# A change to a kernel

A Trainium2 kernel in raw Bass. Each change is traced through the code before it is run; then its result is given, and at the end why.

## The inputs

The reference program's inputs, by name, type and shape:

~~~text
L0_attn_x: float32 [2, 1024, 256]
L0_attn_slope_rate: float32 [16, 1, 1]
L0_attn_W_qkvu: float32 [1024, 256]
L0_attn_W_out: float32 [256, 256]
L0_ffn_wg: float32 [8, 256]
L0_ffn_sh_gate: float32 [512, 256]
L0_ffn_sh_up: float32 [512, 256]
L0_ffn_sh_down: float32 [256, 512]
L0_ffn_ex_gate: float32 [8, 512, 256]
L0_ffn_ex_up: float32 [8, 512, 256]
L0_ffn_ex_down: float32 [8, 256, 512]
L0_c: float32 [2, 256]
L0_wmod: float32 [256, 1536]
~~~

## The kernel

This version passes the check below. Parts that the changes do not touch are left out, as marked.

~~~python
import numpy as np
from contextlib import ExitStack
import concourse.bass as bass
from concourse import mybir
P = 128
B, S, D = 2, 1024, 256
KD = D // P
NH, DH = 16, 16
HP = P // DH
NT = B * S // P
NC = S // P
NE, FF, NSH = 8, 512, 8
KF = FF // P
# ... lines 14 to 17 left out
SHARED_AT = NE * SLOT + 4 * NH * P
NG = TOP * NT + NE - 1
ROW = 2 * D + 4
ACC = B * S + P
LN_EPS, RMS_EPS = 1e-5, 1e-6
GT = 4
XPOOL = 3
RT_PICKED, RT_DONE = 17, 35
def build(nc, t):
# ... lines 27 to 29 left out
    with ctx:
        def sb(name, shape, dt=f32):
            return ctx.enter_context(nc.sbuf_tensor(name, shape, dt))
        def sem(name):
            return ctx.enter_context(nc.semaphore(name))
        wx = sb("wx", [P, SHARED_AT + SLOT], bf16)
        att = wx[:, 0:NE * SLOT].bitcast(f32)
        at = [0]
        def in_att(n):
# ... lines 39 to 49 stand in the diff
        kh = [wqkvu[:, b, 0:2 * D].rearrange("p (k n) -> p k n", n=P) for b in range(2)]
        woutg = sb("woutg", [P, B, KD, D])
        kept = sb("kept", [P, KEPT])
        kept_at = dict(zip(KEPT_PARTS, np.cumsum([0, *KEPT_PARTS.values()]).tolist()))
        def keep(name):
            return kept[:, kept_at[name]:kept_at[name] + KEPT_PARTS[name]]
        ident, ones, rev, tok1, dummy = (keep(n) for n in ("ident", "ones", "rev", "tok1", "dummy"))
# ... lines 57 to 65 left out
        dk = sb("dk", [P, NH, DH])
        nsl = sb("nsl", [P, NH + KD])
# ... lines 68 to 70 left out
        mv1 = sb("mv1", [P, NT, 2])
        rs1 = sb("rs1", [P, 3, NT])
        st2 = sb("st2", [P, 2, 6])
        mv2 = sb("mv2", [P, 2, 2])
        rs2 = sb("rs2", [P, 2, 6])
        logit = sb("logit", [P, NT, NE])
        wmod = h2s[:].rearrange("p t d -> p (t d)").bitcast(f32)[:, 0:KD * 6 * D].rearrange("p (k n) -> p k n", k=KD)
        epst = sb("epst", [P, 2])
        tmp = sb("tmp", [P, 11 * 2 * D + D + ROW - 2 * D])
        used = [0]
        def carve(n, dt=f32):
            words = n if dt == f32 else n // 2
            used[0] += words
            return tmp[:, used[0] - words:used[0]] if dt == f32 else tmp[:, used[0] - words:used[0]].bitcast(dt)
        def two(n=D):
# ... lines 86 to 96 stand in the diff
        sg = [carve(FF) for _ in range(2)]
        hf = [carve(FF) for _ in range(2)]
        hs = [carve(2 * FF, bf16) for _ in range(2)]
        yb = [carve(D) for _ in range(2)]
        hsT = [carve(2 * FF, bf16) for _ in range(2)]
        score = wx[:, NE * SLOT:SHARED_AT].bitcast(f32)
        decay = score[:, 0:NH * P].rearrange("p (h n) -> p h n", h=NH)
        sd = score[:, NH * P:2 * NH * P].rearrange("p (j h n) -> p j h n", j=4, h=4)
        def stage(x, q):
            if isinstance(x, int):
                at_ = (x + 1) * SLOT + 2 * q * PIECE
                return wx[:, at_:at_ + 2 * PIECE].bitcast(f32)
            return wx[:].bitcast(f32)[:, bass.ds((x + 1) * (SLOT // 2) + q * PIECE, PIECE)]
        early_stage = qT.rearrange("p k n -> p (k n)")
        rt = wqkvu[:].rearrange("p k n -> p (k n)")
# ... lines 112 to 118 left out
        lm, ex, pr, eq, pick, m1, m2, pr2, pos = (route3() for _ in range(9))
        gbw = [rt[:, i * D:(i + 1) * D] for i in range(2)]
        mx, sm, rsm, p1, f1, p2, f2, den, rden = (route(NT) for _ in range(9))
# ... lines 122 to 129 left out
        wrow = sb("wrow", [P, B, NG])
        zer = sb("zer", [P, 2])
        dst_i = sb("dst_i", [P, NG], u32)
        ustrict = sb("ustrict", [P, P], bf16)
        onesb = sb("onesb", [P, P], bf16)
        jt = sb("jt", [1, NG])
        cbc = h2s[:].rearrange("p t d -> p (t d)").bitcast(f32)[:, KD * 6 * D:KD * (6 * D + B * P)].rearrange(
# ... lines 137 to 147 stand in the diff
        early = sd.rearrange("p j h n -> p (j h n)").rearrange("p (a b c n) -> p a b c n", a=2, b=B, c=2)
        sgn, mag = early[:, 0], early[:, 1]
        def half(bank, at, n=P):
# ... lines 151 to 157 stand in the diff
        s = {n: sem("s_" + n) for n in names}
        s_xg = [sem(f"s_xg{i}") for i in range(2)]
        s_x = [sem(f"s_xin{g}") for g in range(NT // GT)]
# ... lines 161 to 166 stand in the diff
                c, b = (c - 1, 1) if b == 0 else (c, 0)
            elif k == 2:
                c = c - 1
            if isinstance(c, int) and not (0 <= c < NC):
                return None
            return 2 * c + b, c + NC * b, b
        def steps(eng, step, ahead=None):
# ... lines 174 to 176 left out
            with eng.Fori(2, NC) as c:
# ... lines 178 to 183 left out
        def wait(eng, name, value):
            if not isinstance(value, int) or value > 0:
                eng.wait_ge(s[name] if isinstance(name, str) else name, value)
        def loop(eng, count, body):
            body(0)
            with eng.Fori(1, count) as i:
                body(i)
        def cols(tile):
            return bass.ts(tile, P)
# ... lines 193 to 195 left out
        def attention_over(e):
            e.wait_ge(s["le"], NT)
            e.wait_ge(s["lo"], NT)
            e.wait_ge(s["kvv"], KD * NT)
        def pipeline(eng, step, between=None, begin=-1):
# ... lines 201 to 205 left out
            with eng.Fori(LO, MID, 2) as f:
# ... lines 207 to 233 left out
        def _(e):
            e.dma_start(wmod[:], t["wmod"]).then_inc(s["mod"], 16)
            xin = t["x"].rearrange("(t p) d -> p t d", p=P)
            for g in range(NT // GT):
                e.dma_start(xres[:, GT * g:GT * (g + 1), :], xin[:, GT * g:GT * (g + 1), :]).then_inc(s_x[g], 16)
            e.dma_start(wqkvu[:], t["wqkvu"]).then_inc(s["w"], 16)
# ... lines 240 to 248 left out
            for j in range(0, NG, per):
                m = min(per, NG - j)
                e.dma_start(rows[:, j:j + m, :], zeros[:, 0:m * ROW // 2].rearrange("p (j d) -> p j d", j=m)).then_inc(s["fill"], 16)
                nfill += 16
            e.dma_start(t["acc"][B * S:ACC, :], zeros[:, 0:D].bitcast(f32)).then_inc(s["fill"], 16)
            e.wait_ge(s["fill"], nfill + 16)
            def step(c, b):
                me = late(c, b, 0)
                if me is None:
                    return
                n, tile, _ = me
                if isinstance(c, int) and n == 0:
                    e.wait_ge(s["qe"], 2 * KD * NT // GT)
                    e.wait_ge(s["z0"], 2)
                wait(e, "sg", 4 * n - 4)
                for h in range(HP):
                    rows = slice(h * DH, (h + 1) * DH)
                    e.dma_start(qbd[b][rows, :, h, :], qT[rows, :, cols(tile)]).then_inc(s_qb[b], 16)
# ... lines 267 to 272 left out
            def load_rows(g, p, routed):
                if routed:
# ... lines 275 to 279 left out
                    e.dma_start(xg[p].bitcast(u32).unsqueeze(1),
                                t["xg"].rearrange("(j p) d -> p j d", p=P)[:, bass.ds(row, 1), :]).then_inc(s_xg[p], 16)
                else:
                    if isinstance(g, int) and g < 2:
                        e.wait_ge(s["lo"], g + 1)
                        e.wait_ge(s["tp"], NT)
                    wait(e, "xe", g - 1)
                    e.dma_start(xg[p][:, 0:2 * D].unsqueeze(1), h2s[:, bass.ds(place(g, p), 1), 0:2 * D]).then_inc(s_xg[p], 16)
            def store_shared(g, p):
                wait(e, "ye", g + 1)
                e.dma_start(t["acc"][0:B * S, :].rearrange("(t p) d -> p t d", p=P)[:, bass.ds(place(g, p), 1), :],
# ... lines 291 to 293 left out
            e.wait_ge(s["kh"], NT)
            e.wait_ge(s["qd"], NT)
            e.wait_ge(s["y"], NT)
            e.wait_ge(s["sg"], 4 * NT)
            load_expert(0)
            load_expert(1)
            e.wait_ge(s["lo"], NT)
# ... lines 301 to 311 left out
            for g, done in ((0, None), (1, None), (2, 4), (3, 3), (4, 2), (5, 1)):
                load_rows(NT + g, g % 2, True)
                if done:
                    store_shared(NT - done, done % 2)
            end = NF - (NF - NT) % 2
            with e.Fori(NT + 6, end, 2) as g:
# ... lines 318 to 320 left out
                load_rows(g, g % 2, True)
            e.wait_ge(s["acc"], 16 * NG)
            for i in range(2):
                half_rows = slice(i * S, (i + 1) * S)
                e.dma_start(t["out"][half_rows, :], t["acc"][half_rows, :]).then_inc(s["out"], 16)
            e.wait_ge(s["out"], 32)
        @block.gpsimd
# ... lines 328 to 335 stand in the diff
                at_ = SHARED_AT
                e.tensor_tensor(wx[:, at_ + weights(q, 1):at_ + weights(q, 1) + PIECE],
                                early_stage[:, q * PIECE:(q + 1) * PIECE],
# ... lines 339 to 359 stand in the diff
                    e.tensor_tensor(xn2[:, p], xn2[:, p], modr[:, p, 2], ALU.mult).then_inc(s["ha"], 1)
                    wait(e, "ha", n + 1)
                    wait(e, "tb", n - 1)
                    wait(e, "hi", n - 1)
                    e.tensor_tensor(h2[:, p], xn2[:, p], modr[:, p, 1], ALU.add).then_inc(s["h2"], 1)
                    wait(e, "hi", n + 1)
                    wait(e, "h2", n + 1)
                    e.tensor_tensor(h2s[:, bass.ds(tile, 1), D:2 * D], h2[:, p:p + 1, :],
                                    h2s[:, bass.ds(tile, 1), 0:D], ALU.subtract).then_inc(s["lo"], 1)
# ... lines 369 to 371 left out
            def split_low(x):
# ... lines 373 to 376 left out
                e.tensor_tensor(wx[:, at_ + weights(q, 1):at_ + weights(q, 1) + PIECE], stage(x, q),
                                wx[:, at_ + weights(q, 0):at_ + weights(q, 0) + PIECE], ALU.subtract).then_inc(s["cvp"], 1)
            def dispatch(which, tiles):
                for n in tiles:
                    e.indirect_dma_start(t["xg"], bass.IndirectOffsetOnAxis(ap=(idx1, idx2)[which][:, n:n + 1], axis=0),
# ... lines 382 to 387 left out
            e.tensor_copy(h2s[:, :, 2 * D:ROW].bitcast(f32), pool_w2).then_inc(s["mt2"], 1)
# ... lines 389 to 392 left out
            for g in range(NG):
# ... lines 394 to 397 left out
                e.indirect_dma_start(t["acc"], bass.IndirectOffsetOnAxis(ap=dst_i[:, g:g + 1], axis=0),
                                     yb[g % 2], None, compute_op=ALU.add).then_inc(s["acc"], 16)
        @block.scalar
        def _(e):
# ... lines 402 to 406 left out
            e.activation(cs[:], cT[:], ACT.Silu).then_inc(s["a0"], 1)
            e.wait_ge(s["v0"], 6)
            e.wait_ge(s["v1"], 2)
            for h in range(NH):
                e.activation(decay[:, h, :], lag[:, :], ACT.Exp, scale=nsl[:, h:h + 1]).then_inc(s["a1"], 1)
            for k in range(KD):
                e.activation(dq[:, k, :], posn[:, 0:P], ACT.Exp, scale=nsl[:, NH + k:NH + k + 1])
# ... lines 414 to 426 stand in the diff
                    g = i + NT // GT // B * b
                    e.wait_ge(s["tp"], GT * (B * i + b) + GT)
                    for k in range(KD):
                        ins = e.activation(hT[:, k, bass.ts(g, GT * P)], ps[:, 6 * b + k, :], ACT.Identity,
                                           scale=modc[:, 1, k, b:b + 1], bias=modc[:, 0, k, b:b + 1])
                    ins.then_inc(s["he"], 1)
            e.wait_ge(s["wl"], NPIECE)
            with e.Fori(0, NT // GT // B) as i:
# ... lines 435 to 468 stand in the diff
                    e.activation(h2s[:, bass.ds(tile, 1), 0:D], h2[:, p:p + 1, :], ACT.Copy).then_inc(s["hi"], 1)
                if (me := late(c, b, 1)) is not None:
                    n, tile, p = me
                    wait(e, "mv2", n + 1)
                    e.activation(rs2[:, p, 2:3], mv2[:, p, 1:2], ACT.Sqrt, bias=epst[:, 0:1]).then_inc(s["sd2"], 1)
                if (me := late(c, b, 2)) is not None:
                    n, tile, p = me
                    wait(e, "tb", n + 1)
                    wait(e, "lg", n - 1)
# ... lines 478 to 483 stand in the diff
                e.activation(wx[:, bass.ds(x * SLOT + weights(q, 0), PIECE)], stage(x, q), ACT.Copy).then_inc(s["cva"], 1)
            def step(f, p, routed=None):
                if (y := tile_at(f, 2, p, routed)) and y[2]:
                    g, q, _ = y
                    wait(e, "ht", g - NT + 1)
                    if not isinstance(g, int) or g >= NT + 2:
                        wait(e, "yd", g - 1)
                    e.activation(hsT[q], ps[:, 5, :].bitcast(bf16), ACT.Copy).then_inc(s["he2"], 1)
                if (y := tile_at(f, 2, p, routed)) and y[2]:
                    g, q, _ = y
                    wait(e, "meta0", g - NT + 1)
                    if not isinstance(g, int) or g >= NT + 2:
                        wait(e, "ye", g - 1)
                    e.activation(gbw[q].unsqueeze(1), modr[:, 0, 3:4, :], ACT.Copy,
                                 scale=wrow[:, 0, bass.ds(g - NT, 1)]).then_inc(s["gw"], 1)
                if (y := tile_at(f, 0, p, routed)):
                    g, q, _ = y
# ... lines 501 to 503 left out
                    e.activation(sg[q], ps[:, 1 + 2 * q, :], ACT.Silu).then_inc(s["sl"], 1)
                    if shared and q == 1:
                        split_high((g - 1) // 2, 2)
                    elif shared and not (isinstance(g, int) and g == 0):
# ... lines 508 to 510 left out
                    if isinstance(g, int) and g == 0:
                        e.wait_ge(s["a"], NT)
                    e.activation(hs[q][:, 0:FF], hf[q], ACT.Copy).then_inc(s["hi2"], 1)
                    if shared and q == 0 and not (isinstance(g, int) and g == 0):
# ... lines 515 to 530 left out
        def _(e):
            e.memset(epst[:, 0:1], LN_EPS).then_inc(s["v1"], 1)
            e.memset(epst[:, 1:2], RMS_EPS).then_inc(s["v1"], 1)
            e.wait_ge(s["c"], 32)
            e.tensor_copy(identb[:], ident[:]).then_inc(s["v0"], 1)
            e.tensor_copy(onesb[:], ones[:]).then_inc(s["v0"], 1)
            e.tensor_scalar(ustrict[:], lag, 1.0, None, ALU.is_ge).then_inc(s["v0"], 1)
            e.tensor_scalar(nsl[:, 0:NH], slr[:, :], -1.0, None, ALU.mult).then_inc(s["v0"], 1)
            e.tensor_scalar(nsl[:, NH:NH + KD], slc[:, :], -1.0, None, ALU.mult).then_inc(s["v0"], 1)
            e.tensor_scalar(npos[:, :], posn[:, P:P + 1], -1.0, None, ALU.mult).then_inc(s["v0"], 1)
# ... lines 541 to 543 left out
            pm = half(6, 0, 2 * KD * B).rearrange("p (a k b) -> p a k b", a=2, k=KD)
            e.tensor_copy(modc[:, 0], pm[:, 0])
            e.tensor_scalar(modc[:, 1], pm[:, 1], 1.0, None, ALU.add).then_inc(s["mc"], 1)
            for g in range(NT // GT):
                e.wait_ge(s_x[g], 16)
                for i in range(GT * g, GT * (g + 1)):
                    e.bn_stats(st1[:, i, :], xres[:, i, :]).then_inc(s["st"], 1)
            e.wait_ge(s["st"], NT)
            for i in range(NT):
                e.bn_aggr(mv1[:, i, :], st1[:, i, :]).then_inc(s["mv"], 1)
            e.wait_ge(s["sdv"], 1)
            e.reciprocal(rs1[:, 1, :], rs1[:, 0, :]).then_inc(s["rs"], 1)
            e.wait_ge(s["rs"], 1)
            e.scalar_tensor_tensor(out=rs1[:, 2, :], in0=mv1[:, :, 0], scalar=-1.0, in1=rs1[:, 1, :],
                                   op0=ALU.mult, op1=ALU.mult).then_inc(s["nm"], 1)
            e.wait_ge(s["nm"], 1)
            def normalise(i):
                for b in range(B):
# ... lines 562 to 569 stand in the diff
            for b in range(B):
                src = ps[:, 2 + 2 * b:4 + 2 * b, :].rearrange("p a (c n) -> p (a c) n", c=2)
                e.tensor_copy(modr[:, b, 1:2, :], src[:, 1:2])
                e.tensor_scalar(modr[:, b, 2:3, :], src[:, 2:3], 1.0, None, ALU.add).then_inc(s["vm"], 1)
                for j in (0, 3):
                    e.tensor_scalar(sgn[:, b, j // 3, :], src[:, j], 0.0, 2.0, ALU.is_ge, ALU.mult).then_inc(s["va"], 1)
                    e.wait_ge(s["va"], 2 * b + j // 3 + 1)
                    e.scalar_tensor_tensor(out=mag[:, b, j // 3, :], in0=sgn[:, b, j // 3, :], scalar=-1.0,
                                           in1=src[:, j], op0=ALU.add, op1=ALU.mult).then_inc(s["vb"], 1)
            e.wait_ge(s["vb"], 2 * B)
            e.tensor_scalar(mag, mag, 0.25, None, ALU.max).then_inc(s["vb"], 1)
            e.wait_ge(s["vb"], 2 * B + 1)
            for b in range(B):
                for j in (0, 3):
                    e.scalar_tensor_tensor(out=modr[:, b, j, :], in0=sgn[:, b, j // 3, :], scalar=-1.0,
                                           in1=mag[:, b, j // 3, :], op0=ALU.add, op1=ALU.mult).then_inc(s["vm"], 1)
            e.wait_ge(s["vm"], 3 * B)
            e.wait_ge(s["w"], 32)
            for b in range(B):
# ... lines 589 to 628 stand in the diff
                    wait(e, "nm2", m - 1)
                if me is not None:
# ... lines 631 to 646 stand in the diff
                        e.scalar_tensor_tensor(out=kv[:, p, k, :], in0=kv[:, p, k, :], scalar=bdec[:, k:k + 1],
                                               in1=um[:, k, :], op0=ALU.mult, op1=ALU.add).then_inc(s["kvv"], 1)
                if pr is not None:
                    wait(e, "nm2", m + 1)
                    wait(e, "h2", m - 1)
                    e.tensor_scalar(xn2[:, q:q + 1, :], xres[:, bass.ds(mt, 1), :], rs2[:, q, 3:4], rs2[:, q, 4:5],
                                    ALU.mult, ALU.add).then_inc(s["xn2"], 1)
            count = [0]
            def link(ins):
                ins.then_inc(s["rt"], 1)
# ... lines 657 to 660 left out
            def routing():
                revb = rev[:, :].unsqueeze(1).to_broadcast([P, NT, NE])
                yield link(e.tensor_reduce(mx, logit[:], AX.X, ALU.max))
                yield link(e.tensor_tensor(lm, logit[:], over(mx), ALU.subtract))
                e.wait_ge(s["rex"], 1)
                yield link(e.tensor_reduce(sm, ex, AX.X, ALU.add))
                yield link(e.reciprocal(rsm, sm))
                yield link(e.tensor_tensor(pr, ex, over(rsm), ALU.mult))
                def first_largest(probs, largest, mark, onehot):
                    yield link(e.tensor_reduce(largest, probs, AX.X, ALU.max))
                    yield link(e.tensor_tensor(eq, probs, over(largest), ALU.is_equal))
                    yield link(e.tensor_tensor(pick, eq, revb, ALU.mult))
                    yield link(e.tensor_reduce(mark, pick, AX.X, ALU.max))
                    yield link(e.tensor_tensor(onehot, revb, over(mark), ALU.is_equal))
                yield from first_largest(pr, p1, f1, m1)
                yield link(e.scalar_tensor_tensor(out=pr2, in0=m1, scalar=-2.0, in1=pr, op0=ALU.mult, op1=ALU.add))
# ... lines 677 to 679 left out
                yield link(e.reciprocal(rden, den))
                meta = h2s[:, :, 2 * D:ROW].bitcast(f32)
                e.tensor_tensor(meta[:, :, 0], p1, rden, ALU.mult)
                e.tensor_copy(meta[:, :, 1], tok1[:])
                e.tensor_tensor(pool_w2[:, :, 0], p2, rden, ALU.mult)
                yield link(e.tensor_copy(pool_w2[:, :, 1], tok1[:]))
                e.wait_ge(s["rp"], 1)
                yield link(e.tensor_scalar(tiles_i, half(5, NT * NE, NE), float(P - 1), None, ALU.add))
                yield link(e.tensor_scalar(tiles_s, tiles_i, 7, None, ALU.arith_shift_right))
                yield link(e.tensor_copy(tiles_f, tiles_s))
                yield link(e.tensor_tensor_scan(tiles_end, ones[:, 0:NE], tiles_f, 0.0, ALU.mult, ALU.add))
# ... lines 691 to 706 left out
            def split_low(x, q):
                wait(e, "cvd", NPIECE * x)
                e.wait_ge(s["cva"], NPIECE * x + q + 1)
                if q == 1:
                    wait(e, "cvp", min(x, XPOOL) if isinstance(x, int) else XPOOL)
                e.tensor_tensor(wx[:, bass.ds(x * SLOT + weights(q, 1), PIECE)], stage(x, q),
                                wx[:, bass.ds(x * SLOT + weights(q, 0), PIECE)], ALU.subtract).then_inc(
                                    s["cvd"], 2 if q == 1 and isinstance(x, int) and x < XPOOL else 1)
            def take_rows(f, p, routed):
                if (y := tile_at(f, -1, p, routed)):
                    g, q, _ = y
                    wait(e, "xt", g + 1)
                    wait(e, "u2", g - 1)
                    e.tensor_copy(xT[q].bitcast(u32), ps[:, 0, 0:D].bitcast(u32)).then_inc(s["xe"], 1)
                if (y := tile_at(f, -1, p, routed)) and y[2]:
                    g, q, _ = y
# ... lines 723 to 726 left out
                    e.tensor_scalar(zer[:, 0:1], m[:, 1:2], 0.0, dummy[:, 0:1], ALU.is_equal, ALU.mult).then_inc(s["ge"], 1)
                    e.tensor_scalar(wrow[:, 1, j], m[:, 1:2], float(S), m[:, 0:1], ALU.is_gt, ALU.mult).then_inc(s["ge"], 1)
# ... lines 729 to 732 left out
            def step(f, p, routed=None):
                if not late_rows(f):
                    take_rows(f, p, routed)
                if (y := tile_at(f, 1, p, routed)):
                    g, q, _ = y
                    wait(e, "hi2", g + 1)
                    e.tensor_tensor(hs[q][:, FF:2 * FF], hf[q], hs[q][:, 0:FF], ALU.subtract).then_inc(s["lo2"], 1)
                if (y := tile_at(f, 0, p, routed)):
                    g, q, _ = y
# ... lines 742 to 746 left out
                    e.tensor_tensor(hf[q], ps[:, 2 + 2 * q, :], sg[q], ALU.mult).then_inc(s["hh"], 1)
# ... lines 748 to 751 left out
                if (y := tile_at(f, 3, p, routed)):
                    g, q, _ = y
                    if y[2]:
                        r = g - NT
                        wait(e, "gw", r + 1)
                        e.scalar_tensor_tensor(out=gbw[q].unsqueeze(1), in0=modr[:, 1, 3:4, :], scalar=wrow[:, 1, bass.ds(r, 1)],
                                               in1=gbw[q].unsqueeze(1), op0=ALU.mult, op1=ALU.add).then_inc(s["gy"], 1)
# ... lines 759 to 764 left out
                        e.tensor_tensor(yb[q], ps[:, 6 + q, 0:D], gbw[q], ALU.mult).then_inc(s["ye"], 1)
                    else:
                        wait(e, s_st[q], 8 * (g - q))
                        wait(e, "yd", g + 1)
                        if isinstance(g, int) and g == 0:
                            e.wait_ge(s["h2"], NT)
                        e.tensor_tensor(yb[q], ps[:, 6 + q, 0:D], modr[:, q, 3, :], ALU.mult).then_inc(s["gy"], 1)
                        wait(e, "gy", g + 1)
                        e.tensor_tensor(yb[q].unsqueeze(1), yb[q].unsqueeze(1), xres[:, bass.ds(place(g, q), 1), :],
# ... lines 774 to 776 left out
            def ahead():
                e.wait_ge(s["u"], NT)
                e.wait_ge(s["in_"], NT)
                e.wait_ge(s["kvv"], KD * NT)
# ... lines 781 to 787 left out
            def extra(f):
                for _ in range(share[f]):
# ... lines 790 to 795 left out
        def _(e):
            e.wait_ge(s["a0"], 1)
            e.wait_ge(s["mod"], 16)
            for a in range(2):
                for k in range(KD):
                    for kk in range(KD):
                        ins = e.matmul(half(6, (a * KD + k) * B, B), wmod[:, kk, (a * KD + k) * P:(a * KD + k + 1) * P],
                                       cs[:, kk, :], start=kk == 0, stop=kk == KD - 1)
            ins.then_inc(s["mr"], 1)
            e.wait_ge(s["ccb"], 1)
            for b in range(B):
                for a in range(2):
                    for kk in range(KD):
                        ins = e.matmul(ps[:, 2 + 2 * b + a, :], cbc[:, kk, b, :],
                                       wmod[:, kk, 2 * D + 512 * a:2 * D + 512 * (a + 1)], start=kk == 0, stop=kk == KD - 1)
            ins.then_inc(s["mr"], 1)
            def turn(i):
                for b in range(B):
                    for j in range(GT):
                        n = GT * (B * i + b) + j
                        e.wait_ge(s["xn"], n + 1)
# ... lines 817 to 823 stand in the diff
            loop(e, NT // GT // B, turn)
            e.wait_ge(s["w"], 32)
            e.wait_ge(s["he"], NT // GT)
            e.wait_ge(s["vm"], 3 * B)
# ... lines 828 to 847 stand in the diff
                if j == 0:
                    wait(e, s_qb[p], 16 * HP * (tile - NC * p + 1))
                k = j // 2
                e.matmul(ps[:, 2 + j % 2, :], kh[p][:, k, :],
                         qbd[p][:, k, 4 * (j % 2):4 * (j % 2) + 4, :].rearrange("p h n -> p (h n)"),
# ... lines 853 to 870 stand in the diff
                if me is not None:
                    n, tile, p = me
# ... lines 873 to 879 stand in the diff
                    for k in range(KD):
# ... lines 881 to 904 stand in the diff
                    wait(e, "le", m2)
                    for k in range(KD):
                        ins = e.transpose(half(4, k * P), h2[:, q2, k * P:(k + 1) * P], ident[:])
                    ins.then_inc(s["tb"], 1)
                if me is not None:
                    wait(e, "kd", n + 1)
                    wait(e, "umm", n)
                    for k in range(KD):
# ... lines 913 to 919 stand in the diff
                    wait(e, "hte", m2 + 1)
                    for k in range(KD):
                        ins = e.matmul(half(4, D), h2T[:, q2, k, :], wg[:, k, :], start=k == 0, stop=k == KD - 1)
                    ins.then_inc(s["lg"], 1)
            def turn_rows(g, p, routed):
                wait(e, s_xg[p], 8 * (g - p) + 16)
                wait(e, "xe", g)
                for m in range(4):
                    ins = e.transpose(ps[:, 0, 0:D].bitcast(bf16)[:, m * P:(m + 1) * P], xg[p][:, m * P:(m + 1) * P], identb[:])
                ins.then_inc(s["xt"], 1)
            def slot(g, routed):
# ... lines 931 to 937 stand in the diff
                for part, name, free in ((0, "g", "sl"), (1, "u2", "hh")):
                    wait(e, free, g - 1)
                    n = 0
                    if not routed:
                        for m in range(KF):
                            for n in range(3 * KD):
                                k, (a, w) = n // 3, PASSES[n % 3]
                                off = at_ + weights(part, w) + k * FF + m * P
                                ins = e.matmul(half(1 + 2 * p + part, m * P), wx[:, off:off + P],
                                               xT[p][:, (2 * a + k) * P:(2 * a + k + 1) * P],
                                               start=n == 0, stop=n == 3 * KD - 1)
                        ins.then_inc(s[name], 1)
                        continue
                    for k in range(KD):
                        for a, w in PASSES:
                            ins = e.matmul(ps[:, 1 + 2 * p + part, :], xT[p][:, (2 * a + k) * P:(2 * a + k + 1) * P],
                                           wx[:, bass.ds(at_ + weights(part, w) + k * FF, FF)],
                                           start=n == 0, stop=n == 3 * KD - 1)
                            n += 1
                    ins.then_inc(s[name], 1)
            def turn_inner(g, p):
                wait(e, "lo2", g + 1)
                wait(e, "he2", g - NT)
                for m in range(2 * KF):
                    ins = e.transpose(ps[:, 5, :].bitcast(bf16)[:, m * P:(m + 1) * P], hs[p][:, m * P:(m + 1) * P], identb[:])
                ins.then_inc(s["ht"], 1)
            def down(g, p, routed):
# ... lines 965 to 972 left out
                for k in range(KF):
                    for a, w in PASSES:
                        ins = e.matmul(ps[:, 6 + p, 0:D], inner[:, (KF * a + k) * P:(KF * a + k + 1) * P],
                                       wx[:, bass.ds(at_ + weights(2, w) + k * D, D)],
                                       start=n == 0, stop=n == 3 * KF - 1)
                        n += 1
                ins.then_inc(s["yd"], 1)
# ... lines 980 to 994 left out
            def rank(f):
# ... lines 996 to 1002 left out
                for k in range(NT):
                    ins = e.matmul(half(5, NT * NE, NE), onesb[:], picked[:, k * NE:(k + 1) * NE],
                                   start=False, stop=k == NT - 1, skip_group_check=True)
                ins.then_inc(s["rp"], 1)
            def ahead():
                e.wait_ge(s["vr"], 3 * NT)
                e.wait_ge(s["kd"], NT)
                e.wait_ge(s["sdm"], 4 * NT)
# ... lines 1011 to 1014 left out
            e.wait_ge(s["x1"], NT)
# ... lines 1016 to 1018 left out
def constants():
# ... lines 1020 to 1022 left out
    return dict(
# ... lines 1024 to 1027 left out
        ident=np.eye(P, dtype=f),
        ones=np.ones((P, P), f),
# ... lines 1030 to 1034 left out
def layout(i):
# ... lines 1036 to 1038 left out
    a = dict(
# ... lines 1040 to 1044 left out
        wqkvu=rows(i["L0_attn_W_qkvu"].T),
# ... lines 1046 to 1059 left out
def kernel(**inputs):
# ... lines 1061 to 1066 left out
    t["xg"] = nc.dram_tensor("dispatched", [NG * P, ROW // 2], mybir.dt.uint32).ap()
# ... lines 1068 to 1072 left out
~~~

## The check

Each version is built for the chip and then run in the instruction-level simulator with its race detector on. The run must end, and the outputs must be finite and agree with the reference within bounds. A version can fail by a data race, a semaphore race, a deadlock, NaN or inf, wrong values, a read of memory that it has not written, or a refusal by the build. The simulator fills memory that was never written with NaN and refuses most reads of bytes that still belong to an earlier tile.

## Change 1, to the kernel above

~~~diff
--- before.py
+++ after.py
@@ -39,11 +39,12 @@
             at[0] += n
             return att[:, at[0] - n:at[0]]
         qT = in_att(KD * B * S).rearrange("p (k n) -> p k n", k=KD)
-        uT = in_att(KD * B * S).rearrange("p (k n) -> p k n", k=KD)
         khT = in_att(2 * KD * B * S).rearrange("p (k n) -> p k n", k=2 * KD)
         kT, hT = khT[:, 0:KD], khT[:, KD:2 * KD]
         qbd = [in_att(KD * HP * P).rearrange("p (k h n) -> p k h n", k=KD, h=HP) for _ in range(2)]
-        vbd = [in_att(NH * P).rearrange("p (h n) -> p h n", h=NH) for _ in range(2)]
+        sp = in_att(NH * P).bitcast(bf16).rearrange("p (a j h n) -> p a j h n", a=2, j=4, h=4)
+        utok = in_att(2 * D).rearrange("p (a n) -> p a n", a=2)
+        vp = in_att(2 * D).bitcast(bf16).rearrange("p (a b n) -> p a b n", a=2, b=2)
         xres = sb("xres", [P, NT, D])
         h2s = sb("h2s", [P, NT, ROW], bf16)
         wqkvu = sb("wqkvu", [P, KD, 4 * D])
@@ -86,11 +87,11 @@
             return carve(2 * n).rearrange("p (a n) -> p a n", a=2)
         def two_t():
             return carve(2 * D).rearrange("p (a k n) -> p a k n", a=2, k=KD)
-        xn = two()
-        carve(ROW - 2 * D)
+        xn = tmp[:, 0:4 * D].rearrange("p (a n) -> p a n", a=4)
+        carve(ROW)
         kdec, vtok, qdec, kv = two(), two(), two_t(), two_t()
         um = carve(D).rearrange("p (k n) -> p k n", k=KD)
-        oT, sq, yT, xn2, h2, h2T = two_t(), two_t(), two_t(), two(), two(), two_t()
+        ytok, sq, yT, xn2, h2, h2T = two(), two(), two_t(), two(), two(), two_t()
         used[0] = 0
         xg = [carve(ROW, bf16) for _ in range(2)]
         xT = [carve(2 * D, bf16) for _ in range(2)]
@@ -137,11 +138,6 @@
             "p (k b n) -> p k b n", k=KD, b=B)
         wout = h2s[:].rearrange("p t d -> p (t d)").bitcast(f32)[:, KD * (6 * D + B * P):KD * (7 * D + B * P)].rearrange(
             "p (k n) -> p k n", k=KD)
-        def diag_ap(t_, k):
-            flat = t_.rearrange("p h n -> p (h n)")
-            n0 = k * HP * P
-            part = flat[:, n0:n0 + HP * P]
-            return bass.AP(part.tensor, part.offset, [part.ap[0], [P + DH, HP], [1, DH]])
         ps = ctx.enter_context(nc.psum_tensor("ps", [P, 8, 512], f32))
         tabs = h2T.rearrange("p a k n -> p (a k n)")
         lag, causal, posn = tabs[:, 0:P], tabs[:, P:2 * P], tabs[:, 2 * P:3 * P + 1]
@@ -151,7 +147,7 @@
             return ps[:, bank, at:at + n]
         names = ("w c0 c mod z0 z1 lz v0 a0 v1 a1 v2 p2 v3 mc mr vm va st mv sdv rs nm xn tp he "
                  "qkp kh qkr qe ue "
-                 "vp vr vb kp kd qd s sdm sg oe u umm kvv in_ sq y a r0 r x1 bs mv2 sd2 rc2 nm2 xn2 ha h h2 hi lo "
+                 "vp vr vb vl kp kd qd yt yte sh slo s sdm sg oe u umm kvv in_ sq y a r0 r x1 bs mv2 sd2 rc2 nm2 xn2 ha h h2 hi lo "
                  "tb hte lg le out cc ccb ge "
                  "cva cvd cvp fill ws wh wl rt rex rp sc1 sc2 mt2 "
                  "xt xe g u2 sl hh hi2 lo2 ht he2 yd ye acc gw gy meta0").split()
@@ -161,6 +157,7 @@
         s_st = [sem(f"s_st{i}") for i in range(2)]
         s_ld = [sem(f"s_ld{q}") for q in range(NPIECE)]
         s_qb = [sem(f"s_qb{i}") for i in range(2)]
+        PASSES = ((0, 0), (0, 1), (1, 0))
         block = ctx.enter_context(nc.Block())
         def late(c, b, k):
             if k == 1:
@@ -328,8 +325,6 @@
         def _(e):
             for b in range(2):
                 e.memset(qbd[b], 0.0).then_inc(s["z0"], 1)
-            for b in range(2):
-                e.memset(vbd[b], 0.0).then_inc(s["z1"], 1)
             e.memset(kv, 0.0).then_inc(s["z1"], 1)
             for q in range(NPIECE):
                 e.wait_ge(s["wh"], q + 1)
@@ -339,21 +334,15 @@
                                 wx[:, at_ + weights(q, 0):at_ + weights(q, 0) + PIECE], ALU.subtract).then_inc(s["wl"], 1)
             def step(c, b):
                 if (me := late(c, b, 0)) is not None:
-                    n, tile, _ = me
+                    n, tile, p = me
                     if isinstance(c, int) and n == 0:
                         e.wait_ge(s["qe"], 2 * KD * NT // GT)
-                        e.wait_ge(s["ue"], KD * NT // GT)
                         e.wait_ge(s["p2"], 1)
                     wait(e, "sg", 4 * n - 4)
                     e.tensor_copy(kh[b], khT[:, :, cols(tile)]).then_inc(s["kh"], 1)
                     e.tensor_tensor(qdec[:, b], qT[:, :, cols(tile)], dq[:, :, :], ALU.mult).then_inc(s["qd"], 1)
-                if (me := late(c, b, 1)) is not None:
-                    n, tile, p = me
-                    wait(e, "oe", n + 1)
-                    if isinstance(c, int) and n == 0:
-                        e.wait_ge(s["ue"], KD * NT // GT)
-                    wait(e, "a", n - 1)
-                    e.tensor_tensor(yT[:, p], oT[:, p], uT[:, :, cols(tile)], ALU.mult).then_inc(s["y"], 1)
+                    wait(e, "vr", 3 * n + 2)
+                    e.tensor_tensor(vp[:, p, 1], vtok[:, p, :], vp[:, p, 0], ALU.subtract).then_inc(s["vl"], 1)
                 if (me := late(c, b, 2)) is not None:
                     n, tile, p = me
                     wait(e, "xn2", n + 1)
@@ -414,13 +403,13 @@
                 e.activation(bdec[:, k:k + 1], posn[:, P - 1:P], ACT.Exp, scale=nsl[:, NH + k:NH + k + 1]).then_inc(s["a1"], 1)
             e.activation(dk[:, :, :], slr.unsqueeze(2).to_broadcast([P, NH, DH]), ACT.Exp,
                          scale=npos[:, 0:1]).then_inc(s["p2"], 1)
+            e.wait_ge(s["mv"], NT)
+            e.activation(rs1[:, 0, :], mv1[:, :, 1], ACT.Sqrt, bias=epst[:, 0:1]).then_inc(s["sdv"], 1)
             e.wait_ge(s["ws"], 16 * NPIECE)
             for q in range(NPIECE):
                 at_ = SHARED_AT
                 e.activation(wx[:, at_ + weights(q, 0):at_ + weights(q, 0) + PIECE],
                              early_stage[:, q * PIECE:(q + 1) * PIECE], ACT.Copy).then_inc(s["wh"], 1)
-            e.wait_ge(s["mv"], NT)
-            e.activation(rs1[:, 0, :], mv1[:, :, 1], ACT.Sqrt, bias=epst[:, 0:1]).then_inc(s["sdv"], 1)
             e.wait_ge(s["mc"], 1)
             with e.Fori(0, NT // GT // B) as i:
                 for b in range(B):
@@ -435,34 +424,41 @@
                 for b in range(B):
                     g = i + NT // GT // B * b
                     for j in range(2 * KD):
-                        e.wait_ge(s["qkp"], 3 * KD * (B * i + b) + j + 1)
+                        e.wait_ge(s["qkp"], 2 * KD * (B * i + b) + j + 1)
                         dst = (qT, kT)[j // KD]
                         e.activation(dst[:, j % KD, bass.ts(g, GT * P)], ps[:, j, :], ACT.Silu).then_inc(s["qe"], 1)
-            e.wait_ge(s["z1"], 3)
+            e.wait_ge(s["z1"], 1)
             def step_attention(c, b):
-                if (me := late(c, b, 1)) is not None:
-                    n, tile, p = me
-                    wait(e, "sg", 4 * n + 4)
-                    wait(e, "y", n - 1)
-                    wait(e, "sq", n - 1)
-                    e.activation(oT[:, p], half(5, 0, D).rearrange("p (k n) -> p k n", k=KD), ACT.Copy).then_inc(s["oe"], 1)
+                if (pr := late(c, b, 1)) is not None:
+                    m, _, q = pr
+                    wait(e, "sg", 4 * m + 4)
+                    wait(e, "sq", m - 1)
+                    wait(e, "r0", m - 1)
+                    e.activation(sq[:, q], half(5, 0, D), ACT.Square, accum_out=rs2[:, q, 5:6]).then_inc(s["sq"], 1)
+                def high(me, j):
+                    if me is not None:
+                        n = me[0]
+                        wait(e, "sdm", 4 * n + j + 1)
+                        wait(e, "sg", 4 * n + j - 3)
+                        e.activation(sp[:, 0, j], sd[:, j], ACT.Copy).then_inc(s["sh"], 1)
                 if (me := late(c, b, 0)) is not None:
                     n, tile, p = me
                     wait(e, "vp", n + 1)
                     wait(e, "sg", 4 * n - 4)
-                    diag = vbd[p].rearrange("p h n -> p (h n)")[:, 0:NH * P].rearrange(
-                        "p (k r) -> p k r", k=KD)
                     e.activation(vtok[:, p, :], half(0, 0, D), ACT.Copy).then_inc(s["vr"], 1)
-                    for k in range(KD):
-                        dst = diag_ap(vbd[p], k)
-                        e.activation(dst, half(0, k * P).rearrange("p (h n) -> p h n", h=HP), ACT.Copy).then_inc(s["vr"], 1)
-                if (me := late(c, b, 1)) is not None:
-                    n, tile, p = me
-                    wait(e, "oe", n + 1)
-                    wait(e, "a", n - 1)
-                    e.activation(sq[:, p], oT[:, p], ACT.Square).then_inc(s["sq"], 1)
-                    wait(e, "a", n + 1)
-                    e.activation(rs2[:, p, 0:1], ps[:, 7, D:D + 1], ACT.Sqrt, scale=1.0 / D, bias=epst[:, 1:2]).then_inc(s["r0"], 1)
+                    e.activation(vp[:, p, 0], half(0, 0, D), ACT.Copy).then_inc(s["vr"], 1)
+                    wait(e, "y", n - 1)
+                    e.activation(utok[:, p], half(0, D, D), ACT.Copy).then_inc(s["vr"], 1)
+                me = late(c, b, 0)
+                high(me, 0)
+                if pr is not None:
+                    wait(e, "yt", m + 1)
+                    wait(e, "a", m - 1)
+                    e.activation(yT[:, q], half(5, D, D).rearrange("p (k n) -> p k n", k=KD), ACT.Copy).then_inc(s["yte"], 1)
+                    wait(e, "sq", m + 1)
+                    e.activation(rs2[:, q, 0:1], rs2[:, q, 5:6], ACT.Sqrt, scale=1.0 / D, bias=epst[:, 1:2]).then_inc(s["r0"], 1)
+                high(me, 1)
+                high(me, 2)
                 if (me := late(c, b, 2)) is not None:
                     n, tile, p = me
                     wait(e, "h2", n + 1)
@@ -478,6 +474,7 @@
                     e.activation(h2T[:, p], half(4, 0, D).rearrange("p (k n) -> p k n", k=KD), ACT.Copy).then_inc(s["hte"], 1)
                     wait(e, "lg", n + 1)
                     e.activation(logit[:, bass.ds(tile, 1), :], half(4, D, NE).unsqueeze(1), ACT.Copy).then_inc(s["le"], 1)
+                high(late(c, b, 0), 3)
             def split_high(x, q):
                 wait(e, "cvd", NPIECE * x)
                 e.wait_ge(s_ld[q], 16 * x + 16)
@@ -562,8 +559,8 @@
                     for j in range(GT):
                         n = GT * (B * i + b) + j
                         tile = GT * (i + NT // GT // B * b) + j
-                        wait(e, "tp", n - 1)
-                        e.tensor_scalar(xn[:, j % 2:j % 2 + 1, :], xres[:, bass.ds(tile, 1), :], rs1[:, 1, bass.ds(tile, 1)],
+                        wait(e, "tp", n - 3)
+                        e.tensor_scalar(xn[:, j:j + 1, :], xres[:, bass.ds(tile, 1), :], rs1[:, 1, bass.ds(tile, 1)],
                                         rs1[:, 2, bass.ds(tile, 1)], ALU.mult, ALU.add).then_inc(s["xn"], 1)
             loop(e, NT // GT // B, normalise)
             e.wait_ge(s["mr"], 2)
@@ -589,40 +586,45 @@
                 e.tensor_tensor(woutg[:, b], wout, modr[:, b, 0:1, :].to_broadcast([P, KD, D]), ALU.mult).then_inc(s["v3"], 1)
             e.wait_ge(s["a1"], NH)
             e.tensor_tensor(decay, decay, causal[:, :].unsqueeze(1).to_broadcast([P, NH, P]), ALU.mult).then_inc(s["lz"], 1)
-            with e.Fori(0, NT // GT // B) as i:
-                for b in range(B):
-                    g = i + NT // GT // B * b
-                    for k in range(KD):
-                        e.wait_ge(s["qkp"], 3 * KD * (B * i + b) + 2 * KD + k + 1)
-                        e.tensor_copy(uT[:, k, bass.ts(g, GT * P)], ps[:, 2 * KD + k, :]).then_inc(s["ue"], 1)
             e.wait_ge(s["lz"], 1)
             e.wait_ge(s["p2"], 1)
-            e.wait_ge(s["z1"], 3)
+            e.wait_ge(s["z1"], 1)
             def scores(n, j):
                 wait(e, "s", 4 * n + j + 1)
-                wait(e, "sg", 4 * n + j - 3)
+                wait(e, "slo", 4 * n + j - 3)
                 e.tensor_tensor(sd[:, j], ps[:, 2 + j % 2, :].rearrange("p (h n) -> p h n", h=4),
                                 decay[:, 4 * j:4 * j + 4, :], ALU.mult).then_inc(s["sdm"], 1)
+            def low(n, j):
+                wait(e, "sh", 4 * n + j + 1)
+                e.tensor_tensor(sp[:, 1, j], sd[:, j], sp[:, 0, j], ALU.subtract).then_inc(s["slo"], 1)
             def step_attention(c, b):
                 me, pr = late(c, b, 0), late(c, b, 1)
+                if pr is not None:
+                    m, mt, q = pr
+                    wait(e, "sg", 4 * m + 4)
+                    wait(e, "vr", 3 * m + 3)
+                    wait(e, "yt", m - 1)
+                    e.tensor_tensor(ytok[:, q], half(5, 0, D), utok[:, q], ALU.mult).then_inc(s["y"], 1)
                 if me is not None:
                     n, tile, p = me
                     wait(e, "kp", n + 1)
-                    wait(e, "sg", 4 * n - 4)
+                    wait(e, "u", n - 1)
                     e.tensor_tensor(kdec[:, p, :], half(1, 0, D), dk[:].rearrange("p h d -> p (h d)"), ALU.mult).then_inc(s["kd"], 1)
                     scores(n, 0)
                     scores(n, 1)
+                    low(n, 0)
                 if pr is not None:
-                    m, mt, q = pr
                     wait(e, "r0", m + 1)
                     e.reciprocal(rs2[:, q, 1:2], rs2[:, q, 0:1]).then_inc(s["r"], 1)
                     wait(e, "r", m + 1)
+                    wait(e, "a", m + 1)
                     e.scalar_tensor_tensor(out=xres[:, bass.ds(mt, 1), :], in0=half(7, 0, D).unsqueeze(1), scalar=rs2[:, q, 1:2],
                                            in1=xres[:, bass.ds(mt, 1), :], op0=ALU.mult, op1=ALU.add).then_inc(s["x1"], 1)
                 if pr is not None:
                     wait(e, "x1", m + 1)
                 if me is not None:
                     scores(n, 2)
+                    low(n, 1)
                 if pr is not None:
                     e.bn_stats(st2[:, q, :], xres[:, bass.ds(mt, 1), :]).then_inc(s["bs"], 1)
                     wait(e, "bs", m + 1)
@@ -631,16 +633,18 @@
                     scores(n, 3)
                 if pr is not None:
                     e.bn_aggr(mv2[:, q, :], st2[:, q, :]).then_inc(s["mv2"], 1)
-                    wait(e, "sd2", m + 1)
-                    e.reciprocal(rs2[:, q, 3:4], rs2[:, q, 2:3]).then_inc(s["rc2"], 1)
                 if me is not None:
+                    low(n, 2)
                     wait(e, "u", n + 1)
                     e.tensor_tensor(um, half(6, 0, D).rearrange("p (k n) -> p k n", k=KD), headm[:], ALU.mult).then_inc(s["umm"], 1)
                 if pr is not None:
+                    wait(e, "sd2", m + 1)
+                    e.reciprocal(rs2[:, q, 3:4], rs2[:, q, 2:3]).then_inc(s["rc2"], 1)
                     wait(e, "rc2", m + 1)
                     e.scalar_tensor_tensor(out=rs2[:, q, 4:5], in0=mv2[:, q, 0:1], scalar=-1.0, in1=rs2[:, q, 3:4],
                                            op0=ALU.mult, op1=ALU.mult).then_inc(s["nm2"], 1)
                 if me is not None:
+                    low(n, 3)
                     wait(e, "umm", n + 1)
                     wait(e, "in_", n + 1)
                     for k in range(KD):
@@ -817,7 +821,7 @@
                         if j == 0:
                             wait(e, "he", B * i + b - 1)
                         for k in range(KD):
-                            ins = e.transpose(half(6 * b + k, j * P), xn[:, j % 2, k * P:(k + 1) * P], ident[:])
+                            ins = e.transpose(half(6 * b + k, j * P), xn[:, j, k * P:(k + 1) * P], ident[:])
                         ins.then_inc(s["tp"], 1)
             e.wait_ge(s["c"], 32)
             e.wait_ge(s["mc"], 1)
@@ -828,20 +832,16 @@
             def project(i):
                 for b in range(B):
                     g = i + NT // GT // B * b
-                    for j in range(3 * KD):
+                    for j in range(2 * KD):
                         done = B * i + b
-                        if j < 2 * KD:
-                            wait(e, "qe", 2 * KD * done - 2 * KD + j + 1 if not isinstance(done, int) or done else 0)
-                        else:
-                            wait(e, "ue", KD * done - KD + (j - 2 * KD) + 1 if not isinstance(done, int) or done else 0)
-                        col = j * P if j < 2 * KD else 3 * D + (j - 2 * KD) * P
+                        if not isinstance(done, int) or done:
+                            e.wait_ge(s["qe"], 2 * KD * done - 2 * KD + j + 1)
                         for kk in range(KD):
-                            ins = e.matmul(ps[:, j, :], wqkvu[:, kk, col:col + P], hT[:, kk, bass.ts(g, GT * P)],
+                            ins = e.matmul(ps[:, j, :], wqkvu[:, kk, j * P:(j + 1) * P], hT[:, kk, bass.ts(g, GT * P)],
                                            start=kk == 0, stop=kk == KD - 1)
                         ins.then_inc(s["qkp"], 1)
             loop(e, NT // GT // B, project)
             e.wait_ge(s["qe"], 2 * KD * NT // GT)
-            e.wait_ge(s["ue"], KD * NT // GT)
             e.wait_ge(s["v3"], B)
             def qk(n, tile, p, j):
                 wait(e, "sdm", 4 * n + j - 1)
@@ -853,18 +853,19 @@
                          start=True, stop=True).then_inc(s["s"], 1)
             def inter(n, p, k):
                 if k == 0:
-                    wait(e, "oe", n)
+                    wait(e, "sq", n)
+                    wait(e, "y", n)
                     wait(e, "qd", n + 1)
                     wait(e, "kvv", KD * (n - 1))
-                ins = e.matmul(half(5, k * P), kv[:, p, k, :], qdec[:, p, k, :], start=True, stop=False)
+                ins = e.matmul(half(5, k * P), qdec[:, p, k, :], kv[:, p, k, :], start=True, stop=False, skip_group_check=True)
                 if k == 1:
                     ins.then_inc(s["in_"], 1)
             def values(n, p, j):
-                wait(e, "sdm", 4 * n + j + 1)
-                k = j // 2
-                for h in range(4):
-                    ins = e.matmul(half(5, k * P), vbd[p][:, 4 * j + h, :], sd[:, j, h, :],
-                                   start=False, stop=j % 2 == 1 and h == 3)
+                wait(e, "slo", 4 * n + j + 1)
+                for h in range(4 * j, 4 * j + 4):
+                    for i, (a, v) in enumerate(PASSES):
+                        ins = e.matmul(half(5, h * DH, DH), sp[:, a, j, h % 4, :], vp[:, p, v, h * DH:(h + 1) * DH],
+                                       start=False, stop=i == 2, skip_group_check=True)
                 ins.then_inc(s["sg"], 1)
             def step_attention(c, b):
                 me, pr, pp = late(c, b, 0), late(c, b, 1), late(c, b, 2)
@@ -873,7 +874,7 @@
                     wait(e, "vr", 3 * n)
                     wait(e, "kh", n + 1)
                     for kk in range(KD):
-                        ins = e.matmul(half(0, 0, D), kh[p][:, KD + kk, :], wqkvu[:, kk, 2 * D:3 * D],
+                        ins = e.matmul(ps[:, 0, :], kh[p][:, KD + kk, :], wqkvu[:, kk, 2 * D:4 * D],
                                        start=kk == 0, stop=kk == KD - 1)
                     ins.then_inc(s["vp"], 1)
                     wait(e, "kd", n)
@@ -881,24 +882,29 @@
                         ins = e.transpose(half(1, k * P), kh[p][:, k, :], ident[:])
                     ins.then_inc(s["kp"], 1)
                     qk(n, tile, p, 0)
-                    qk(n, tile, p, 1)
                 if pr is not None:
                     m, mt, q = pr
-                    wait(e, "sq", m + 1)
                     wait(e, "y", m + 1)
+                    wait(e, "yte", m)
+                    for k in range(KD):
+                        ins = e.transpose(half(5, D + k * P), ytok[:, q, k * P:(k + 1) * P], ident[:])
+                    ins.then_inc(s["yt"], 1)
+                if me is not None:
+                    qk(n, tile, p, 1)
+                    inter(n, p, 0)
+                    inter(n, p, 1)
+                if pr is not None:
+                    wait(e, "yte", m + 1)
                     wait(e, "x1", m)
-                    for k in range(KD):
-                        e.matmul(half(7, D), sq[:, q, k, :], ones[:], start=k == 0, stop=k == KD - 1)
                     for k in range(KD):
                         ins = e.matmul(half(7, 0, D), yT[:, q, k, :], woutg[:, q, k, :], start=k == 0, stop=k == KD - 1)
                     ins.then_inc(s["a"], 1)
                 if me is not None:
-                    inter(n, p, 0)
-                    wait(e, "vr", 3 * n + 3)
+                    qk(n, tile, p, 2)
+                    wait(e, "vl", n + 1)
                     values(n, p, 0)
-                    qk(n, tile, p, 2)
+                    qk(n, tile, p, 3)
                     values(n, p, 1)
-                    qk(n, tile, p, 3)
                 if pp is not None:
                     m2, _, q2 = pp
                     wait(e, "h2", m2 + 1)
@@ -913,7 +919,6 @@
                         ins = e.matmul(half(6, k * P), kdec[:, p, k * P:(k + 1) * P], vtok[:, p, k * P:(k + 1) * P],
                                        start=True, stop=True)
                     ins.then_inc(s["u"], 1)
-                    inter(n, p, 1)
                     values(n, p, 2)
                     values(n, p, 3)
                 if pp is not None:
@@ -931,7 +936,6 @@
                 if not routed:
                     return SHARED_AT
                 return e.value_load(slot_of[0:1, bass.ds(g - NT, 1)], min_val=0, max_val=(NE - 1) * SLOT)
-            PASSES = ((0, 0), (0, 1), (1, 0))
             def gate_up(g, p, routed):
                 at_ = slot(g, routed)
                 wait(e, "xe", g + 1)
~~~

### Trace

1. Hunks, in the diff's order.
- att carving: `uT` and `vbd` go; `sp`, `utok`, `vp` come.
- tmp carving: `xn` becomes four slots; `oT` becomes `ytok`.
- `diag_ap` goes. Semaphores vl, yt, yte, sh, slo are added. `PASSES` moves up.
- Pool: the `vbd` memsets go (z1 ends at 1), the `ue` waits and `yT` product go, and the `vp` low half comes.
- ACT: `sdv` moves up; qkp is counted by 2*KD; the attention step is rewritten with `high`.
- DVE: `xn` uses slot j; the `uT` copies go; `low` and `ytok` come.
- PE: the projection has 2*KD parts; `inter`, `values` and the step order change (banks 0, 5, 7).

2. Space. Removed: uT with KD*B*S = 4096 words and two vbd of 2048, so 8192. Added: sp 2048, utok 512, vp 512, so 3072. att shrinks. In tmp, xn was 512 words plus ROW-2*D = 4. Now `carve(ROW)` takes 516 words, and `xn` views words 0 to 1023. Words 516 to 1023 overlap kdec and the first 508 - 512 < 0 words of vtok, that is, kdec only. kdec is first written in attention, after transposes that PE issues behind `turn`. This closes.

3. `xn` slots. DVE now waits `tp` n-3 before writing slot j = n % 4. For n=4 it waits for tp 1, which is tile 0's transpose, the previous user of slot 0. For n=15 it waits for 12, tile 11. Four slots match.

4. Projection. PE's increments are 2*KD = 4 per group, and ACT waits `2 * KD * (B * i + b) + j + 1`: group 0 has 1..4, the last of 4 groups 13..16. The reuse wait on qe for done=1, j=0 is 1, which is ACT's read of that bank. The counts agree. z1 is incremented once, by the `kv` memset, and waited for at 1.

5. vr, utok and vp. ACT increments vr three times per tile (vtok, vp high, utok). Pool waits `3 * n + 2`, so vtok and vp high are written before the subtraction. PE waits `vl` n+1 before `values`. vp[p] is rewritten only after `sg` 4n-4, tile n-2's last values. utok[p] waits y n-1, tile n-2's reader. These close.

6. sp and sd. `high(me, j)` waits `sdm` 4n+j+1 and sg 4n+j-3, so the previous tile's values j have read sp[:, :, j]. `scores` waits slo 4n+j-3, so the previous low has read sd[:, j]. `low` waits sh 4n+j+1 and also follows the sg wait through `high`. No slot is overwritten early.

7. Does bank 5 keep the inter-chunk sum? `inter` starts columns 0:128 and then 128:256, both with `start=True`, back to back; `values` follows with start=False. The Trainium skill's PSUM page says that a first matmul clears the written bits of the whole 2 KiB bank on its quadrants. The second `inter` therefore clears the bits over 0:128, and the first `values` matmul of each head 0 to 7 overwrites the kv part. The removed order finished values 0 and 1 before `inter(n, p, 1)`. From the chunk where kv is nonzero, those eight heads lose their state term. This is a wrong-value fault if the run gets that far.

8. Bank 5 between engines. DVE's ytok product and ACT's Square both wait only for `sg` 4m+4 and may read the bank together; `inter` waits sq and y but not yte, while ACT may still be reading half(5, D). The Trainium skill's PSUM page counts two engines on one bank and quadrant as a collision, even at disjoint columns or for two reads. This is a possible conflict that depends on timing and on whether the simulator checks banks.

9. Can the new chain of waits run? Trip n=0: there is no pr and no pp. PE issues vp, kp, qk 0, qk 1, inter, qk 2, then values 0, which wait for slo 1. DVE does scores 0, 1, low 0 (sh 1 from ACT's `high(me, 0)`). ACT then does high 1 and 2. DVE's scores 2, low 1, scores 3, low 2 follow. With no pp, ACT reaches `high(late(c, b, 0), 3)` at once, sh becomes 4, low 3 makes slo 4, and values 3 ends. Trip n=0 runs.

10. Trip n=1: pr is m=0. PE's transposes wait for y 1, then ACT copies yT (yte 1) after high 0, PE makes `a`, ACT makes r0, DVE makes x1 and goes on to scores 2. On ACT, high 1 and 2 come after r0, and need sdm 6 and 7. PE's qk 2 follows `a`. No cycle appears here.

11. Trip n=2: now `late(c, b, 2)` gives m2=0, since it takes c-1 with the same b. ACT's order at the end of the step is: hi, sd2, hte, `wait(e, "lg", n + 1)` with its n=0 (lg 1), the logit copy, and only then `high(late(c, b, 0), 3)`, which raises sh from 11 to 12.

12. PE's order in the same trip: values 0, qk 3, values 1, the tb transposes, u, `values(n, p, 2)`, `values(n, p, 3)`, then the second `if pp is not None:` block with `wait(e, "hte", m2 + 1)` and the lg matmuls. `values(2, p, 3)` first waits slo 4*2+3+1 = 12.

13. Who makes slo 12? Only DVE's `low(2, 3)`, which waits sh 12. Could sh 12 come from anything else? `high` is its only incrementer, four per tile; before the last `high` of this trip sh is 4+4+3 = 11. Could lg 1 come earlier? The first lg increment belongs to m2=0, in this very trip, behind values 3 on PE.

14. So ACT waits for lg 1, which PE issues only after slo 12, which DVE raises only after sh 12, which ACT raises only after lg 1. PE's early start of weight loads does not help: the wait on slo stands in PE's stream ahead of the lg matmuls, and the skill says that matmuls keep program order. The cycle lies wholly in printed lines and holds on every schedule.

15. Ranking: the three-engine cycle at tile 2 is certain and stops the run before outputs exist. The cleared bits of bank 5 would give wrong values only in a run that ends. The bank overlap between engines is possible from tile 1 on, but is uncertain. The forecast is a hang in the attention pipeline.

Verdict before the run: it deadlocks (chance of passing: 3 in 100).

### Result

The version failed with a data race.

~~~text
PsumBankConflict: PSUM bank conflict (core 0): DVE READ(ps) and the earlier Activation READ(ps) both use PSUM bank 5, partitions 0-31, and nothing orders them: the earlier instruction is Activation instruction #62 and engine DVE is only synchronized with Activation instructions through #61.
Prior Instruction I-1136 : ACT Activation wait:S[s_sg]>=4 out=[dt.float32@tmp_set+3332:[[5892, 128], [1, 256]], dt.float32@rs2_set+5:[[12, 128], [1, 1]]] in=[dt.float32@ps_set+2560:[[4096, 128], [1, 256]], 0, 1, 0] func=ActivationFunctionType.Square  update:S[s_sq]++1
Current Instruction I-1887 : DVE TensorTensor wait:S[s_vr]>=3 out=[dt.float32@tmp_set+2820:[[5892, 128], [1, 256]]] in=[dt.float32@ps_set+2560:[[4096, 128], [1, 256]], dt.float32@wx_set+18432:[[31744, 128], [1, 256]]] op=AluOpType.mult  update:S[s_y]++1
~~~

## Trying a fix

Step 8 found it: I-1136 is ACT's `Square`, I-1887 DVE's `ytok` product, whose `vr` wait for 3 reaches Activation #61, not #62. DVE must wait for `sq`, and `inter` for `yte`. The faults of steps 7 and 14 are mended too.

~~~diff
--- before.py
+++ after.py
@@ -468,4 +468,5 @@
                     wait(e, "mv2", n + 1)
                     e.activation(rs2[:, p, 2:3], mv2[:, p, 1:2], ACT.Sqrt, bias=epst[:, 0:1]).then_inc(s["sd2"], 1)
+                high(late(c, b, 0), 3)
                 if (me := late(c, b, 2)) is not None:
                     n, tile, p = me
@@ -475,5 +476,4 @@
                     wait(e, "lg", n + 1)
                     e.activation(logit[:, bass.ds(tile, 1), :], half(4, D, NE).unsqueeze(1), ACT.Copy).then_inc(s["le"], 1)
-                high(late(c, b, 0), 3)
             def split_high(x, q):
                 wait(e, "cvd", NPIECE * x)
@@ -605,4 +605,5 @@
                     wait(e, "vr", 3 * m + 3)
                     wait(e, "yt", m - 1)
+                    wait(e, "sq", m + 1)
                     e.tensor_tensor(ytok[:, q], half(5, 0, D), utok[:, q], ALU.mult).then_inc(s["y"], 1)
                 if me is not None:
@@ -855,4 +856,5 @@
                 if k == 0:
                     wait(e, "sq", n)
+                    wait(e, "yte", n)
                     wait(e, "y", n)
                     wait(e, "qd", n + 1)
@@ -893,5 +895,4 @@
                     qk(n, tile, p, 1)
                     inter(n, p, 0)
-                    inter(n, p, 1)
                 if pr is not None:
                     wait(e, "yte", m + 1)
@@ -920,4 +921,5 @@
                                        start=True, stop=True)
                     ins.then_inc(s["u"], 1)
+                    inter(n, p, 1)
                     values(n, p, 2)
                     values(n, p, 3)
~~~

Square, product, transposes, `yT` copy and `inter` now take bank 5 in turn. ACT's last `high` follows `sd2`, so `slo` no longer depends on `lg`. The second `inter` comes after values 0 and 1, so its bit clear loses no sum; `in_` still precedes the wait for it. The added waits close no cycle in the printed order. Left-out lines of the expert pipeline remain the main risk. Chance of passing: 77 in 100.

The patched version passed the check.

The pass confirms that the patched version meets the check, but no hunk was tested alone, and it was not run on a chip. It cures the fault. "`vr` wait for 3 reaches Activation #61" is false: `vr` 3 is tile 0's `utok` copy, and four `high` copies follow it before Square. "DVE must wait" is too strong; Square could wait for `y` instead, if the transposes into bank 5 then wait for `sq`. `inter` gives up its overlap with the `yT` copy.

## Why change 1 failed

The message and the Trainium skill's PSUM page give the rule: two engines that use one bank and quadrant at the same time collide, two reads included, and the check reports the pair when nothing orders it. In its attention step, the original kernel let only ACT read bank 5, into `oT`. On a chip the run could go wrong: the skill reports the error and mostly wrong data for overlapping ScalarE and VectorE reads. Whether they overlap here is not run.

The trace in hindsight. Step 8 found the exact pair, then called it a conflict "that depends on timing and on whether the simulator checks banks". That was assumed. The check lists data races, and the reported test is whether anything orders the two, not whether they overlap. Its "both wait only for `sg` 4m+4" is inexact, since each has further waits, but none of them orders the pair. Step 8 also left out the transposes into `half(5, D + k * P)`, which wait for `y` while Square may be reading.

Step 15 then ranked the tile 2 cycle first as certain. The traced cycle holds on the printed lines, but the pair belongs to tile 0 and is issued in trip n=1, before trip n=2. Comparing the trips in steps 10 and 11 would have put the conflict first.

The cycle (steps 11 to 14) and the cleared bits of step 7 are shown by neither run. The patched version has neither, nor step 8's overlap of `inter` with the `yT` copy, so its pass does not show what each would have done alone.

To carry over. When a change makes a second engine read or write a PSUM bank in the same quadrant, look for a wait, or a chain of waits, that orders the two accesses, even if both are reads. If none exists, rank that conflict by the trip in which the pair is issued, against any cycle that closes in a later trip.
